# A change to a kernel

A Trainium2 kernel in raw Bass. Each change is traced through the code before it is run; then its result is given, and at the end why.

## The inputs

From the reference program:

~~~python
kernel_name = 'mk_metaformer_d2_conv_nchw256_r4_a5b920'
~~~

The reference program's inputs, by name, type and shape:

~~~text
x: float32 [16, 64, 56, 56]
L0_conv_w_l: float32 [1, 16, 3, 3, 3]
L0_conv_b_l: float32 [1]
L0_conv_w_r: float32 [1, 16, 3, 3, 3]
L0_conv_b_r: float32 [1]
L0_ffn_Wg: float32 [64, 8]
L0_ffn_bg: float32 [8]
L0_ffn_W1: float32 [8, 64, 256]
L0_ffn_b1: float32 [8, 256]
L0_ffn_W2: float32 [8, 256, 64]
L0_ffn_b2: float32 [8, 64]
L1_conv_weights: float32 [36864, 1]
L1_conv_real_scaling_factor: float32 [1, 64, 1, 1]
L1_ffn_Wr: float32 [64, 8]
L1_ffn_br: float32 [8]
L1_ffn_W1: float32 [8, 64, 128]
L1_ffn_b1: float32 [8, 128]
L1_ffn_W2: float32 [8, 128, 64]
L1_ffn_b2: float32 [8, 64]
L1_ffn_gamma: float32 [64]
L1_ffn_beta: float32 [64]
~~~

## The kernel

This version passes the check below. Parts that the changes do not touch are left out, as marked.

~~~python
from contextlib import ExitStack
import concourse.bass as bass
from concourse import mybir
F32 = mybir.dt.float32
F32R = mybir.dt.float32r
BF16 = mybir.dt.bfloat16
I32 = mybir.dt.int32
ALU = mybir.AluOpType
ACT = mybir.ActivationFunctionType
AX = mybir.AxisListType
P = 128
T, C, HH, WW = 16, 64, 56, 56
# ... lines 13 to 17 left out
TW = ROWS * WW
SUB = 4
GW = TW // SUB
HALF = 16
E = 8
H0 = 256
CH0 = H0 // P
F1 = 128
PADW = WW + 2
# ... lines 27 to 33 stand in the diff
CG = CHUNK * SUB * 2
# ... lines 35 to 41 stand in the diff
CAPACITY = float(-(-T * PIX * 5 // (4 * E)))
ROUND = 12582912.0
EPS_C, EPS_T = 1e-6, 1e-5
def build(nc, A, out):
    top = ExitStack()
    semaphores = []
    def sem(ctx, name):
        s = ctx.enter_context(nc.semaphore(name))
        semaphores.append(s)
        return s
    def sbuf(ctx, name, shape, dt=F32):
        return ctx.enter_context(nc.sbuf_tensor(name, shape, dt))
    def psum(ctx, name, shape, dt=F32):
        return ctx.enter_context(nc.psum_tensor(name, shape, dt))
    def dram(name, shape, dt=F32):
        return nc.dram_tensor(name, shape, dt).ap()
    GPART = dram("scr_gate_part", [NT, P, TW // 4])
    Z = dram("scr_gated", [NT, 4 * HALF, TW])
    XN2 = dram("scr_xn2", [DT, P, TW])
# ... lines 61 to 67 stand in the diff
    WSEL = dram("scr_wsel", [NP, 4])
    X = sbuf(top, "X", [P, NT, TW])
    CEN = sbuf(top, "centre", [P, P])
# ... lines 71 to 73 left out
    def tile(x, n):
        return x[:, bass.ds(n, 1), :].rearrange("p o w -> p (o w)")
# ... lines 76 to 79 left out
    def wait(engine, s, value):
        if not isinstance(value, int) or value > 0:
            engine.wait_ge(s, value)
    def units(engine, n):
        yield 0
        with engine.Fori(1, n) as i:
            yield i
# ... lines 87 to 92 left out
    class Norm:
        def __init__(self, ctx, tag, nx, nv, depth=2, group=0, xc=None, split=None):
# ... lines 95 to 98 left out
            if split:
                self.sq_hi = sbuf(ctx, tag + "_sq_hi", [P, depth, TW], F32R)
                self.sq_lo = sbuf(ctx, tag + "_sq_lo", [P, depth, TW], F32R)
                self.squared_hi, self.squared_lo = sem(ctx, tag + "_squared_hi"), sem(ctx, tag + "_squared_lo")
# ... lines 103 to 107 left out
            self.centred, self.squared, self.var_ready, self.seeded = (
                sem(ctx, tag + s) for s in ("_centred", "_squared", "_var_ready", "_seeded"))
            self.seed_squared, self.q_done, self.g_done, self.normed = (
                sem(ctx, tag + s) for s in ("_seed_squared", "_q_done", "_g_done", "_normed"))
# ... lines 112 to 115 left out
        def at(self, m, bufs):
# ... lines 117 to 161 left out
        def dve_newton(self, dve, n, m, eps):
            b = self.at(m, self.depth)
            dve.wait_ge(self.seed_squared, n + 1)
            dve.scalar_tensor_tensor(out=self.q[:, b], in0=self.var[:, self.at(m, self.nv), 0:TW], scalar=eps,
                                     in1=self.rr[:, b], op0=ALU.add, op1=ALU.mult).then_inc(self.q_done, 1)
            dve.wait_ge(self.q_done, n + 1)
            dve.scalar_tensor_tensor(out=self.g[:, b], in0=self.q[:, b], scalar=-3.0,
                                     in1=self.r[:, b], op0=ALU.add, op1=ALU.mult).then_inc(self.g_done, 1)
# ... lines 170 to 177 left out
    with top:
        moe0 = ExitStack()
# ... lines 180 to 185 left out
        loaded, bordered = sem(gates, "gates_loaded"), sem(gates, "gates_bordered")
        with ExitStack() as ctx:
# ... lines 188 to 195 left out
            zero_set, cleared = sem(ctx, "p1_zero"), sem(ctx, "p1_cleared")
            consts, eps_set, x_first, added = (sem(ctx, "p1_" + s) for s in ("consts", "eps", "x_first", "added"))
            x_in = [sem(ctx, f"p1_x{b}") for b in range(2)]
            part_ready, part_copied = sem(ctx, "p1_part"), sem(ctx, "p1_part_copied")
            xn_stored = [sem(ctx, f"p1_xn_stored{b}") for b in range(4)]
            gp_stored = [sem(ctx, f"p1_gp_stored{b}") for b in range(2)]
            with nc.Block() as block:
                @block.sync
                def _(sp):
# ... lines 205 to 220 left out
                    sp.dma_start(CEN[:], A["centre"]).then_inc(consts, 16)
                    sp.dma_start(AVG[:], A["average"]).then_inc(consts, 16)
                    sp.dma_start(gw[:], A["gate_w"]).then_inc(consts, 16)
# ... lines 224 to 226 left out
                    sp.dma_start(gs[:], A["gate_sel"]).then_inc(loaded, 16)
                    sp.dma_start(gbc[:], A["gate_bc"]).then_inc(loaded, 16)
                    sp.dma_start(gb[:], A["gate_b"]).then_inc(loaded, 16)
# ... lines 230 to 246 left out
                def _(pe):
                    pe.wait_ge(consts, 48)
# ... lines 249 to 326 left out
        with ExitStack() as ctx:
# ... lines 328 to 330 left out
            summed, tanhed, spread, gated, stored = (
                sem(ctx, "p2_" + s) for s in ("summed", "tanhed", "spread", "gated", "stored"))
            with nc.Block() as block:
                def store(engine, h):
                    for k in range(KT):
                        engine.wait_ge(gated, 4 * (k + 1))
# ... lines 337 to 343 left out
                def _(dve):
                    for k in range(KT):
                        for f in range(4):
                            dve.wait_ge(spread, 4 * k + f + 1)
                            dve.tensor_tensor(z[:, f, k], bps[:, (4 * k + f) % 6, 0:TW], z[:, f, k], ALU.mult).then_inc(gated, 1)
                @block.tensor
                def _(pe):
                    pe.wait_ge(loaded, 16 * (3 + NP))
                    pe.wait_ge(bordered, 4)
                    def gate_sums(i):
# ... lines 354 to 360 left out
                        mm.then_inc(summed, 1)
# ... lines 362 to 371 left out
                def _(act):
                    act.wait_ge(loaded, 16 * (3 + NP))
                    for i in range(2):
                        act.wait_ge(summed, i + 1)
                        used = GS * min(4, KT - 4 * i)
                        act.activation(gt[0:used, i], gps[0:used, i, 0:TW], ACT.Tanh, bias=gb[0:used]).then_inc(tanhed, 1)
                    store(act, 1)
# ... lines 379 to 386 stand in the diff
        ends = sbuf(moe0, "scan_ends", [GW, NCH, NPR])
        gaps = sbuf(moe0, "pair_gap", [GW, NCH * CG])
        lower = sbuf(moe0, "first_is_lower", [GW, NCH * CG])
        move = sbuf(moe0, "moved_rows", [GW, 2, 2, SUB * SUBW])
        sent, fixed = [sem(moe0, f"p4s_sent{b}") for b in range(2)], sem(moe0, "p4s_fixed")
        rows_in = [sem(moe0, f"p4s_rows{b}") for b in range(2)]
        NJ = ST // 2
# ... lines 394 to 397 left out
                .then_inc(rows_in[j % 2], 16)
        def send(pool, j, ahead):
            pool.wait_ge(rows_in[j % 2], 16 * (j // 2 + 1))
# ... lines 401 to 407 stand in the diff
            for g in range(16):
                if g == 8 and j + 1 < NJ:
                    ahead(j + 1)
                sub, im = divmod(g, 2)
                pool.indirect_dma_start(XS, bass.IndirectOffsetOnAxis(pos[:, 16 * j + g:16 * j + g + 1], 0),
                                        rows_[:, sub, ROWW * im:ROWW * im + ROWW], None).then_inc(sent[j % 2], 16)
        with ExitStack() as ctx:
# ... lines 415 to 428 left out
            lo = sbuf(ctx, "rank_lo", [GW, CG])
            code = sbuf(ctx, "rank_code", [GW, CG])
            seen = sbuf(ctx, "rank_seen", [GW, NPR, CG])
# ... lines 432 to 434 left out
            row = sbuf(ctx, "row_counts", [GW, NCH, NPR])
            nb = sbuf(ctx, "pair_blocks", [GW, 3, NPR])
            end_b = sbuf(ctx, "pair_end", [GW, NPR])
# ... lines 438 to 444 stand in the diff
            pidi = sbuf(ctx, "pair_of_block_i", [GW, 2], I32)
            rps = psum(ctx, "rows_psum", [P, 2, 512])
            dps = psum(ctx, "shift_psum", [P, 512])
            ln = Norm(ctx, "ln2", 3, 2)
            consts, prepared, shifted, added, rows_ready, raw_done, lg_done, rank_done = (
                sem(ctx, "p3_" + s) for s in ("consts", "prepared", "shifted", "added", "rows_ready", "raw", "lg_done", "rank"))
            place_done, counted, thp_done, pid_out = (sem(ctx, "p3_" + s) for s in ("place", "counted", "tanh", "pid"))
            z_in = [sem(ctx, f"p3_z{b}") for b in range(2)]
            xn_stored = [sem(ctx, f"p3_xn_stored{b}") for b in range(4)]
            raw_stored = [sem(ctx, f"p3_raw_stored{b}") for b in range(2)]
# ... lines 455 to 474 left out
            with nc.Block() as block:
                @block.sync
                def _(sp):
                    def load(n, b):
                        left, right = (0, HALF), (HALF, 2 * HALF)
                        for at, first, a, (c0, c1) in parts(n, left, right):
                            for i, m, k in runs(first):
                                sp.dma_start(win[at:at + c1 - c0, b, i:i + k], Z[m:m + k, 2 * HALF * a + c0:2 * HALF * a + c1]
                                             .rearrange("k c w -> c k w")).then_inc(z_in[b], 16)
                    sp.dma_start(sel[:], A["shift_sel"]).then_inc(consts, 16)
                    sp.dma_start(rg[:], A["rows_gate"]).then_inc(consts, 16)
# ... lines 486 to 491 stand in the diff
                    for n in range(NT + 6):
                        g = n + 3
                        if g % 4 == 0 and g < NT:
                            wait(sp, shifted, g - 4)
                            load(g, g // 4 % 2)
                        if ST <= n - 5 < NT:
                            sp.wait_ge(ln.normed, n - 4)
                            sp.dma_start(XN2[n - 5 - ST], xn[:, (n - 5) % 4]).then_inc(xn_stored[(n - 5) % 4], 16)
                        if 0 <= n - 6 < ST:
# ... lines 501 to 505 left out
                    for b in range(2):
                        sp.wait_ge(raw_stored[b], 16 * ST // 2)
# ... lines 508 to 511 left out
                def _(pool):
                    def stored_rows(j):
                        for b in range(2):
                            pool.wait_ge(raw_stored[b], 16 * (j + 1))
                    def fetch_stored(j):
# ... lines 517 to 528 stand in the diff
                        pe.matmul(dps[:, 0:TW], sel[:], win[:, n // 4 % 2, n % 4], start=True, stop=True).then_inc(shifted, 1)
                    def count_rows():
                        pe.wait_ge(place_done, COUNT_STEPS)
                        for c in range(NCH):
# ... lines 533 to 535 left out
                        for c in range(NCH):
                            mm = pe.matmul(total_of, ones[:], row[:, c], start=(c == 0), stop=(c == NCH - 1))
# ... lines 538 to 566 left out
                def _(act):
                    def copy_rows(n):
                        wait(act, lg_done, n - 1)
                        wait(act, raw_stored[n % 2], 16 * (min(n, ST) // 2))
# ... lines 571 to 577 left out
                    for n in range(NT + 5):
# ... lines 579 to 584 left out
                        if n == RANKED:
                            act.wait_ge(rank_done, RANK_STEPS * NCH)
                            act.activation(thp[:], gaps[:], ACT.Tanh, scale=0.5).then_inc(thp_done, 1)
                @block.vector
                def _(dve):
                    for e in range(E):
# ... lines 591 to 597 stand in the diff
                            k = n % CHUNK * SUB * 2
                            to = lgs[:, n // CHUNK % 2, k:k + SUB * 2, :]
                        else:
                            to = LG[:, (n - ST) * SUB * 2:(n - ST + 1) * SUB * 2, :]
                        dve.tensor_tensor(to.rearrange("p (s i) e -> p s (i e)", i=2), raw[:, n % 2, :, 2 * ROWW:],
                                          bg[:].rearrange("p (s i) e -> p s (i e)", i=2), ALU.add).then_inc(lg_done, 1)
                    def norm(n):
                        ln.dve_newton(dve, n, n, EPS_T)
                        wait(dve, rows_ready, 2 * (n - 3))
                        if n - 4 >= ST:
                            dve.wait_ge(xn_stored[n % 4], 16 * ((n - ST) // 4))
# ... lines 609 to 655 left out
                    def place_step(s):
                        if s == 0:
                            dve.wait_ge(rank_done, RANK_STEPS * NCH)
                        wait(dve, place_done, s)
                        b = s - COUNT_STEPS - WEIGHT_STEPS
                        c, t = divmod(s - BASED, 3)
                        k, v = divmod(s - PLACED, 2)
                        if s == 0:
                            ins = dve.tensor_copy(row[:, :, 0], ends[:, :, 0])
                        elif s == 1:
# ... lines 666 to 677 stand in the diff
                        elif b == 1:
                            ins = dve.tensor_scalar(nb[:, 1], nb[:, 0], ROUND, None, ALU.add)
# ... lines 680 to 739 left out
        S = sbuf(moe0, "tokens", [P, 2, TW])
        WB = sbuf(moe0, "w_bc", [P, 2, E, TW])
# ... lines 742 to 753 left out
        wps = psum(moe0, "w_psum", [P, 2, 512])
        consts, prepared, top2_done, tanh_done, transposed, copied = (
            sem(moe0, "p4_" + s) for s in ("consts", "prepared", "top2", "tanh", "transposed", "copied"))
        tok_in = [sem(moe0, f"p4_tok{b}") for b in range(2)]
        wb_in = [sem(moe0, f"p4_wb{b}") for b in range(2)]
        wt_stored = [sem(moe0, f"p4_wt_stored{b}") for b in range(2)]
        SN = E * CH0
        NU = DT // 2
# ... lines 762 to 766 left out
        def load_tokens(sp, n, b):
            sp.dma_start(S[:, b], XN2[bass.ds(n, 1)].rearrange("o p w -> (o p) w")).then_inc(tok_in[b], 16)
# ... lines 769 to 772 left out
        def store_weights(sp, u):
            for b in range(2):
                sp.wait_ge(copied, 2 * u + b + 1)
                for s in range(SUB):
                    sp.dma_start(WT[bass.ds(2 * u + b, 1), :, GW * s:GW * (s + 1)]
                                 .rearrange("o r w -> (o r) w"), wtt[32 * s:32 * s + 2 * E, b])\
                        .then_inc(wt_stored[b], 16)
        def transpose_weights(pe, u):
            pe.wait_ge(top2_done, TOP2_STEPS * (u + 1))
            wait(pe, copied, 2 * u)
# ... lines 783 to 788 left out
        def copy_weights(act, u):
            for b in range(2):
                act.wait_ge(transposed, 2 * u + 2)
                wait(act, wt_stored[b], 16 * SUB * u)
                act.activation(wtt[:, b], weights_psum(b), ACT.Copy).then_inc(copied, 1)
# ... lines 794 to 797 left out
        def top2_step(dve, u, s):
# ... lines 799 to 823 left out
            elif s in (14, 15):
                ins = dve.tensor_tensor(chosen[:, s - 14], chosen[:, s - 14],
                                        w12[:, s - 14].unsqueeze(2).broadcast_to(over), ALU.mult)
# ... lines 827 to 830 left out
        with ExitStack() as ctx:
            pr = sbuf(ctx, "weighted", [P, 2, TW])
# ... lines 833 to 843 stand in the diff
            up_done, gelu_done, down_done, weighted, summed, joined, halved = (
                sem(ctx, "p4_" + s) for s in ("up", "gelu", "down", "weighted", "summed", "joined", "halved"))
# ... lines 846 to 857 stand in the diff
            xt_psum = wps[0:C, 1, 0:BT]
            def y_psum(b):
                return yp[:, b, 0:BT]
            def back_psum(s):
# ... lines 862 to 871 stand in the diff
                for i in range(2):
                    for m in range(4):
                        step(4 * i + m, m)
                with engine.Fori(2, NB // 4 - 2) as i:
                    for m in range(4):
                        step(4 * i + m, m)
# ... lines 878 to 886 stand in the diff
                    def fetch_next(j):
                        fetch(pool, j)
# ... lines 889 to 905 stand in the diff
                        n = 2 * u + b
                        sp.wait_ge(wt_stored[b], 16 * SUB * (u + 2))
                        sp.wait_ge(up_done, SN * n + SN)
                        sp.wait_ge(weighted, E * n + E)
                        load_tokens(sp, n + 2, b)
                        load_weights(sp, n + 2, b)
                    def load_rows(n, b):
                        sp.dma_start(tkb[:, b].rearrange("p s w -> p (s w)"),
                                     XS.rearrange("(n p s) c -> n p (s c)", p=P, s=2)[bass.ds(n, 1)]
                                     .rearrange("o p w -> (o p) w")).then_inc(tk_in[b], 16)
# ... lines 916 to 919 left out
                    def step(n, m):
                        if isinstance(n, int) and n == NB:
                            return
                        if not isinstance(n, int) or n + 5 < NB:
                            sp.wait_ge(share_done, n + 2)
# ... lines 925 to 929 left out
                    sp.dma_start(w1[:], A["w1"]).then_inc(consts, 16)
                    for b in range(2):
                        load_tokens(sp, b, b)
                    sp.dma_start(b1[:], A["b1"]).then_inc(consts, 16)
# ... lines 934 to 950 stand in the diff
                    for n in range(3):
# ... lines 952 to 966 stand in the diff
                        if s == 0:
                            pe.wait_ge(tok_in[b], 16 * u + 16)
                        wait(pe, gelu_done, SN * (2 * u + b) + s - 1)
                        for j in range(2):
                            for a in range(2):
                                rows_of, half = slice(C * a, C * a + C), slice(C * j, C * j + C)
                                at = s * P + C * j
                                mm = pe.matmul(hp[half, s % 2, a, 0:TW], w1[rows_of, at:at + C], S[rows_of, b, :],
                                               start=True, stop=True)
                        mm.then_inc(up_done, 1)
                    def ups(u, b, e):
                        for c in range(CH0):
                            up(u, b, CH0 * e + c)
                    def downs(u, b, e):
                        for c in range(CH0):
# ... lines 982 to 985 left out
                            for a in range(2):
                                for r in range(2):
                                    half = slice(C * r, C * r + C)
                                    mm = pe.matmul(yp[C * a:C * a + C, r, 0:TW], w2[half, e, c, :],
                                                   hs[half, s % (2 * CH0), a, :],
# ... lines 991 to 1015 stand in the diff
                    def turn_tokens(n, m):
                        for s in range(2):
                            tr = pe.transpose(xt_psum[:, P * s:P * s + P], tkb[:, m % 4, s, 0:C], ident[:])
                        tr.then_inc(turn, 1)
# ... lines 1020 to 1029 left out
                    def block_down(n, m, c):
# ... lines 1031 to 1033 left out
                        for h in range(2):
                            at = H0 + (h * CH0 + c) * C
# ... lines 1036 to 1038 left out
                    def turn_out(n, m):
                        pe.wait_ge(ys_done, n + 1)
                        wait(pe, yo_done, 2 * n)
                        for s in range(2):
                            tr = pe.transpose(back_psum(s), ys[:, m % 2, P * s:P * s + P], ident[:])
                        tr.then_inc(back, 1)
                    def step(n, m):
                        if in_blocks(n + 2):
                            tokens_wait(n + 2, m + 2)
                        for c in range(CH0):
# ... lines 1049 to 1051 left out
                            turn_tokens(n + 2, m + 2)
                        for c in range(CH0):
                            if in_blocks(n):
# ... lines 1055 to 1079 stand in the diff
                        for k in range(4 * E):
                            e, c = divmod(k % SN, CH0)
                            act.wait_ge(up_done, 2 * SN * u + k + 1)
                            wait(act, down_done, 2 * SN * u + k + 1 - 2 * CH0)
                            act.activation(hs[:, k % (2 * CH0)], hp[:, k % 2, :, 0:TW], ACT.Gelu, bias=b1[:, e, c:c + 1])\
                                .then_inc(gelu_done, 1)
                            if k == 2 * CH0 + 1 and ahead:
                                copy_weights(act, u + 1)
                            if k == CH0 * (SLOT[GAP_STEP] + 3) - 1 and top2:
                                tanh(act, u + 2)
# ... lines 1090 to 1095 left out
                    def block_out(n, m):
                        act.wait_ge(b_down, 2 * n + 2)
                        wait(act, back, n - 1)
                        act.activation(ys[:, m % 2], y_psum(m % 2), ACT.Identity, bias=wpb[:, m % 4, PWC - 1:PWC])\
                            .then_inc(ys_done, 1)
                    def step(n, m):
                        if in_blocks(n - 1):
                            block_out(n - 1, (m - 1) % 4)
                        for c in range(CH0):
# ... lines 1105 to 1125 stand in the diff
                            n = 2 * u + b
                            x = tile(X, ST + n)
                            if e == 0:
                                dve.wait_ge(wb_in[b], 32 * u + 32)
                            dve.wait_ge(down_done, SN * n + CH0 * (e + 1))
                            wait(dve, weighted, E * n + e)
                            dve.tensor_scalar(both[:], yp[:, 0, 0:TW], b2[:, e:e + 1], None, ALU.add).then_inc(halved, 1)
                            dve.wait_ge(halved, E * n + e + 1)
                            dve.tensor_tensor(both[:], yp[:, 1, 0:TW], both[:], ALU.add).then_inc(joined, 1)
                            dve.wait_ge(joined, E * n + e + 1)
                            wait(dve, summed, E * n + e - 1)
                            dve.tensor_tensor(pr[:, e % 2], both[:], WB[:, b, e, :], ALU.mult).then_inc(weighted, 1)
                            if top2:
                                for s in range(TOP2_STEPS):
                                    if SLOT[s] == k:
                                        top2_step(dve, u + 2, s)
# ... lines 1142 to 1165 stand in the diff
                        if in_blocks(n + 2):
                            keep_tokens(n + 2, m + 2)
                        if in_blocks(n - 1):
                            weigh_rows(n - 1, (m - 1) % 4)
                    for e in range(E):
                        dve.memset(countdown[:, :, e], float(E - e)).then_inc(prepared, 1)
                    dve.memset(wst[:], 0.0).then_inc(prepared, 1)
                    dve.wait_ge(prepared, E + 1)
# ... lines 1174 to 1187 stand in the diff
        br = sbuf(tail, "b_route", [NP, 2, E])
        tie = sbuf(tail, "tie_goes_to", [NP, 2, E, E])
        gam = sbuf(tail, "gamma", [P, 1])
        bet = sbuf(tail, "beta", [P, 1])
        tail_in = sem(tail, "tail_in")
        with ExitStack() as ctx:
# ... lines 1194 to 1204 left out
            consts, signed, zeroed, pad_hi_done, pad_lo_done, conv_done, x3_done = (
                sem(ctx, "p5_" + s) for s in ("consts", "signed", "zeroed", "pad_hi", "pad_lo", "conv", "x3"))
            average_ready = sem(ctx, "p5_average")
            stored = [sem(ctx, f"p5_stored{b}") for b in range(2)]
# ... lines 1209 to 1219 left out
            with nc.Block() as block:
                @block.sync
                def _(sp):
                    sp.dma_start(cwraw[:], A["conv_w"]).then_inc(consts, 16)
                    for a in range(2):
                        sp.dma_start(sf[C * a:C * a + C, :], A["factor"]).then_inc(consts, 16)
                    for a in range(2):
                        sp.dma_start(wr[C * a:C * a + C, :], A["w_route"]).then_inc(tail_in, 16)
                        sp.dma_start(gam[C * a:C * a + C, :], A["gamma"]).then_inc(tail_in, 16)
                        sp.dma_start(bet[C * a:C * a + C, :], A["beta"]).then_inc(tail_in, 16)
# ... lines 1230 to 1241 left out
                def _(pe):
# ... lines 1243 to 1272 left out
                    pe.wait_ge(signed, 1)
# ... lines 1274 to 1279 left out
                def _(act):
# ... lines 1281 to 1295 left out
                    act.wait_ge(consts, 48)
                    act.activation(cw[:], cwraw[:], ACT.Sign).then_inc(signed, 1)
# ... lines 1298 to 1302 left out
                def _(dve):
# ... lines 1304 to 1319 left out
                    def step(n, m):
# ... lines 1321 to 1324 left out
                        dve.scalar_tensor_tensor(out=x, in0=cps[:, m % 2, 0:TW], scalar=sf[:, 0:1], in1=x,
                                                 op0=ALU.mult, op1=ALU.add).then_inc(x3_done, 1)
# ... lines 1327 to 1330 left out
                    dve.wait_ge(consts, 48)
# ... lines 1332 to 1358 left out
        with ExitStack() as ctx:
# ... lines 1360 to 1374 left out
            s_v, s_mm, s_a, s_out = (sem(ctx, "p6_" + s) for s in ("v", "mm", "a", "out"))
# ... lines 1376 to 1460 left out
        with ExitStack() as ctx:
# ... lines 1462 to 1475 left out
            hs = sbuf(ctx, "hidden1", [P, 2, 4, TW])
# ... lines 1477 to 1481 left out
            hp = psum(ctx, "hidden1_psum", [P, 2, 2, 512])
# ... lines 1483 to 1506 left out
            with nc.Block() as block:
                @block.sync
                def _(sp):
                    sp.dma_start(idr[:], IDX.rearrange("(o j) s -> o (j s)", o=1)).then_inc(idx_in, 16)
                    def load_weights(p, b):
                        chosen = [sp.value_load(idr[0:1, bass.ds(p * 4 + q, 1)], min_val=0, max_val=E - 1) for q in range(4)]
                        for s in range(2):
                            for a in range(2):
                                e = chosen[2 * a + s]
                                sp.dma_start(w1s[C * a:C * a + C, b, s],
                                             A["w1_l1"][bass.ds(e, 1)].rearrange("o c f -> (o c) f")).then_inc(w1_in[b], 16)
                        for q, e in enumerate(chosen):
# ... lines 1519 to 1523 left out
                            sp.dma_start(b2r[C * a:C * a + C, b, s:s + 1],
                                         A["b2_l1"][bass.ds(e, 1)].rearrange("o c u -> (o c) u")).then_inc(w_in[b], 16)
# ... lines 1526 to 1604 left out
                def _(act):
                    for k in range(KT):
                        act.dma_start(u[:, 0, k], XN4[k]).then_inc(tok_in[0][k], 16)
                        if k == 0:
                            act.dma_start(wse[:], WSEL.rearrange("j s -> (j s)").partition_broadcast(P)
                                          .rearrange("p (j s) -> p j s", s=4)).then_inc(consts, 16)
# ... lines 1611 to 1638 left out
                def _(pool):
                    def second(p, k):
                        pool.wait_ge(q_done, KT * p + k + 1)
                        pool.tensor_tensor(sq[:, k], sq[:, k], r[:, k], ALU.mult).then_inc(q2_done, 1)
# ... lines 1643 to 1647 left out
                def _(dve):
                    def weigh(p, b):
# ... lines 1650 to 1655 left out
                        dve.tensor_scalar(w2n[:, b], w2m[:, b], -1.0 / C, None, ALU.mult).then_inc(w2_mean, 1)
                        dve.wait_ge(b2_a, p + 1)
                        dve.scalar_tensor_tensor(out=b2s[:, b], in0=b2_psum[:, 1:2], scalar=wsh[:, bass.ds(p, 1), 1],
                                                 in1=b2t[:, b], op0=ALU.mult, op1=ALU.add).then_inc(b2_done, 1)
# ... lines 1660 to 1669 left out
                    def first(p, k):
                        dve.wait_ge(seeded, KT * p + k + 1)
                        dve.scalar_tensor_tensor(out=sq[:, k], in0=var_psum(k), scalar=EPS_T, in1=r[:, k],
                                                 op0=ALU.add, op1=ALU.mult).then_inc(q_done, 1)
                    def factor(p, b, k):
                        n, v = KT * p + k, (KT * b + k) % 2
                        dve.wait_ge(q2_done, n + 1)
                        dve.scalar_tensor_tensor(out=g[:, v], in0=sq[:, k], scalar=-3.0, in1=r[:, k],
                                                 op0=ALU.add, op1=ALU.mult).then_inc(g_done, 1)
                    def finish(p, b, k):
                        n, v = KT * p + k, (KT * b + k) % 2
                        dve.wait_ge(g_done, n + 1)
                        dve.scalar_tensor_tensor(out=nrm[:, v], in0=u[:, b, k], scalar=hgam[:, 0:1], in1=g[:, v],
                                                 op0=ALU.mult, op1=ALU.mult).then_inc(normed, 1)
# ... lines 1684 to 1699 left out
                    dve.tensor_scalar(hgam[:], gam[:], -0.5, None, ALU.mult).then_inc(scaled, 1)
                    dve.wait_ge(consts, 16)
# ... lines 1702 to 1710 left out
def kernel(**inputs):
# ... lines 1712 to 1746 left out
    for im in range(2):
        rows_gate[C * im:C * im + C, ROWW * im:ROWW * im + C] = np.eye(C)
    rows_gate[:, 2 * ROWW:] = w_gate.reshape(P, 2 * E)
    a["rows_gate"] = rows_gate
    shift_sel = zeros(2, 2, 2 * HALF, 2, C)
    for im in range(2):
        shift_sel[0, im, :, im, :2 * HALF] = np.eye(2 * HALF)
        shift_sel[1, im, :, im, :2 * HALF] = -np.eye(2 * HALF)
# ... lines 1755 to 1760 stand in the diff
    pair_w = zeros(NPR, P, PWC)
    for i, pair in enumerate(pairs):
        for h, e in enumerate(pair):
            pair_w[i, C * h:C * h + C, 0:H0] = first[e]
            pair_w[i, :, H0 + h * CH0 * C:H0 + (h + 1) * CH0 * C] = second[e].reshape(P, CH0 * C)
            pair_w[i, :, H0 + 2 * CH0 * C + h:PWC - 1:2] = v["L0_ffn_b1"][e].reshape(CH0, P).T
# ... lines 1767 to 1794 left out
~~~

## The check

Each version is built for the chip and then run in the instruction-level simulator with its race detector on. The run must end, and the outputs must be finite and agree with the reference within bounds. A version can fail by a data race, a semaphore race, a deadlock, NaN or inf, wrong values, a read of memory that it has not written, or a refusal by the build. The simulator fills memory that was never written with NaN and refuses most reads of bytes that still belong to an earlier tile.

## Change 1, to the kernel above

~~~diff
--- before.py
+++ after.py
@@ -27,7 +27,7 @@
 NQ = 4
 GM = NQ * 2 * 3
 GS = 32
-ST = 32
+ST = 40
 DT = NT - ST
 CHUNK = 8
 NCH = ST // CHUNK
@@ -35,7 +35,8 @@
 NPR = E * (E - 1) // 2
 BT = 256
 NB = -(-((ST * TW * 2 + NPR * (BT - 1)) // BT) // 4) * 4
-ROWW = C + 2
+ROWW = C + 3
+SPARE = 4 * 2 * P
 SUBW = 2 * ROWW + 2 * E
 PWC = H0 + 2 * CH0 * C + 2 * CH0 + 1
 ZF = NB * BT * ROWW // P // NT
@@ -61,7 +62,7 @@
     WT = dram("scr_wtok", [DT, 2 * E, TW])
     ROWS_OF = dram("scr_rows", [ST, GW, SUB * SUBW])
     XS = dram("scr_sorted", [NB * BT, ROWW])
-    YS = dram("scr_sorted_out", [NB * BT, C])
+    YS = dram("scr_moe_out", [SPARE + ST * GW * SUB * 2, C])
     PID = dram("scr_pair_of_block", [GW, 2], I32)
     XN4 = dram("scr_xn4", [NT, P, TW])
     IDX = dram("scr_idx", [NP, 4], I32)
@@ -379,8 +380,8 @@
         gates.close()
         LG = sbuf(moe0, "logits", [GW, DT * SUB * 2, E])
         pos = sbuf(moe0, "position", [GW, ST * SUB * 2], I32)
-        pw = sbuf(moe0, "pair_weights", [GW, ST * SUB * 2, 2])
-        hs = sbuf(moe0, "hidden", [P, 2 * CH0, 2, TW])
+        pw = sbuf(moe0, "pair_weights", [GW, ST * SUB * 2, 3])
+        hs = sbuf(moe0, "hidden", [P, 2 * CH0 + 1, 2, TW])
         onehot = hs[0:GW].rearrange("p k a w -> p (k a w)").bitcast(BF16)\
             .rearrange("p (c j g) -> p c j g", c=NCH, j=NPR)
         rank = sbuf(moe0, "rank", [GW, NCH, CG])
@@ -401,7 +402,7 @@
             rows_ = move[:, j % 2].rearrange("p t (s w) -> p (t s) w", w=SUBW)
             for im in range(2):
                 at = ROWW * im + C
-                pool.tensor_copy(rows_[:, :, at:at + 2],
+                pool.tensor_copy(rows_[:, :, at:at + 3],
                                  pw[:, 16 * j:16 * j + 16, :].rearrange("p (q i) v -> p q i v", i=2)[:, :, im])\
                     .then_inc(fixed, 1)
             pool.wait_ge(fixed, 2 * j + 2)
@@ -438,7 +439,6 @@
             beg_b = sbuf(ctx, "pair_begin", [GW, NPR])
             base = sbuf(ctx, "pair_base", [GW, NCH, NPR])
             found = sbuf(ctx, "base_found", [GW, CG])
-            signed = sbuf(ctx, "half_tanh", [GW, NCH * CG])
             thp = sbuf(ctx, "pair_tanh", [GW, NCH * CG])
             past = sbuf(ctx, "pairs_past", [GW, NPR])
             pidf = sbuf(ctx, "pair_of_block", [GW, 2])
@@ -486,6 +486,7 @@
                     sp.dma_start(bg[:].rearrange("p s e -> p (s e)"), A["b_gate"].partition_broadcast(GW))\
                         .then_inc(consts, 16)
                     sp.dma_start(code_of[:], A["pair_code"].partition_broadcast(GW)).then_inc(consts, 16)
+                    sp.dma_start(gaps[:], A["row_id"]).then_inc(consts, 16)
                     sp.dma_start(before[:], A["before"]).then_inc(consts, 16)
                     sp.dma_start(lane[:], A["lane"]).then_inc(consts, 16)
                     load(0, 0)
@@ -517,12 +518,13 @@
                         stored_rows(j)
                         fetch(pool, j)
                     fetch_stored(0)
+                    pool.wait_ge(prepared, E + 2)
                     for j in range(EARLY):
                         pool.wait_ge(place_done, BASED + 3 * (2 * j // CHUNK) + 3)
                         send(pool, j, fetch_stored)
                 @block.tensor
                 def _(pe):
-                    pe.wait_ge(consts, 96)
+                    pe.wait_ge(consts, 112)
                     def shift(n):
                         if n % 4 == 0:
                             pe.wait_ge(z_in[n // 4 % 2], loaded_by(n))
@@ -591,7 +593,9 @@
                         dve.memset(down_from[:, :, e], float(E - e)).then_inc(prepared, 1)
                     dve.memset(ones[:], 1.0).then_inc(prepared, 1)
                     dve.wait_ge(prepared, E + 1)
-                    dve.wait_ge(consts, 96)
+                    dve.wait_ge(consts, 112)
+                    dve.tensor_copy(pw[:, :, 2], gaps[:]).then_inc(prepared, 1)
+                    dve.wait_ge(prepared, E + 2)
                     def keep_logits(n):
                         dve.wait_ge(raw_done, 2 * n + 2)
                         if n < ST:
@@ -666,12 +670,12 @@
                             ins = dve.tensor_tensor(row[:, :, 1:], ends[:, :, 1:], ends[:, :, :NPR - 1], ALU.subtract)
                         elif s == 2:
                             dve.wait_ge(thp_done, 1)
-                            ins = dve.scalar_tensor_tensor(out=signed[:], in0=lower[:], scalar=-0.5, in1=thp[:],
+                            ins = dve.scalar_tensor_tensor(out=thp[:], in0=lower[:], scalar=-0.5, in1=thp[:],
                                                            op0=ALU.add, op1=ALU.mult)
                         elif s == 3:
-                            ins = dve.tensor_scalar(pw[:, :, 0], signed[:], 0.5, None, ALU.add)
+                            ins = dve.tensor_scalar(pw[:, :, 0], thp[:], 0.5, None, ALU.add)
                         elif s == 4:
-                            ins = dve.tensor_scalar(pw[:, :, 1], signed[:], -1.0, 0.5, ALU.mult, ALU.add)
+                            ins = dve.tensor_scalar(pw[:, :, 1], thp[:], -1.0, 0.5, ALU.mult, ALU.add)
                         elif b == 0:
                             dve.wait_ge(counted, 1)
                             ins = dve.tensor_scalar(nb[:, 0], total_of, 1.0 / BT, 0.5 - 0.5 / BT, ALU.mult, ALU.add)
@@ -833,11 +837,14 @@
             both = sbuf(ctx, "joined_halves", [P, TW])
             wpb = sbuf(ctx, "block_weights", [P, 4, PWC])
             tkb = sbuf(ctx, "block_rows", [P, 4, 2, ROWW])
-            xs = sbuf(ctx, "block_tokens", [P, 2, BT])
-            ys = sbuf(ctx, "block_out", [P, 2, BT])
-            share = sbuf(ctx, "block_shares", [P, 4, 2, 2])
-            part = sbuf(ctx, "block_part", [P, 2, 2, C])
-            yo = sbuf(ctx, "block_rows_out", [P, 2, 2, C])
+            share = sbuf(ctx, "block_shares", [P, 4, 2, 3])
+            spare_row = sbuf(ctx, "spare_row", [P, 4, 2])
+            row_to = sbuf(ctx, "block_row_to", [P, 4, 2], I32)
+            spare = WB[:, 0].rearrange("p e w -> p (e w)")
+            yo = spare[:, 0:8 * C].rearrange("p (b s c) -> p b s c", b=4, s=2)
+            xs = spare[:, 12 * C:12 * C + 2 * BT].rearrange("p (b t) -> p b t", b=2)
+            ys = spare[:, 12 * C + 2 * BT:12 * C + 4 * BT].rearrange("p (b t) -> p b t", b=2)
+            part = spare[:, 8 * C:12 * C].rearrange("p (b s c) -> p b s c", b=2, s=2)
             pidr = sbuf(ctx, "pair_of_block_r", [1, 2 * GW], I32)
             hp = psum(ctx, "hidden_psum", [P, 2, 2, 512])
             yp = psum(ctx, "y_psum", [P, 2, 512])
@@ -846,12 +853,10 @@
             pid_in, turned, turned_in = (sem(ctx, "p4s_" + s) for s in ("pid", "turned", "turned_added"))
             turn, share_done, xs_done, b_up, b_gelu, b_down, ys_done, back, part_done, yo_done = (
                 sem(ctx, "p4s_" + s) for s in ("turn", "share", "xs", "up", "gelu", "down", "ys", "back", "part", "yo"))
+            row_to_done = sem(ctx, "p4s_row_to")
             wp_in = [sem(ctx, f"p4s_w{b}") for b in range(4)]
             tk_in = [sem(ctx, f"p4s_tok{b}") for b in range(4)]
-            y_out = [sem(ctx, f"p4s_y{b}") for b in range(2)]
-            got = [sem(ctx, f"p4s_got{b}") for b in range(4)]
-            D1 = NU // 2
-            ONE = SUB * SUBW
+            y_out = [sem(ctx, f"p4s_y{b}") for b in range(4)]
             flat = move[:].rearrange("p b t w -> p (b t w)")
             def gathered(k):
                 return flat[:, (k % 4) * SUB * 2 * C:(k % 4 + 1) * SUB * 2 * C]
@@ -862,10 +867,15 @@
                 return wps[:, 0, P * s:P * s + P]
             def hidden(b, c, h):
                 return hs[:, CH0 * b + c, h, 0:BT]
-            def dense_before(engine, body):
-                for u in units(engine, D1 - 1):
-                    body(u)
-                body(D1 - 1)
+            def rows_done(engine):
+                for b in range(4):
+                    engine.wait_ge(y_out[b], 32 * NB // 4)
+            def load_sum(engine, k):
+                wait(engine, turned, k - 3)
+                engine.dma_start(gathered(k), YS[SPARE + GW * SUB * 2 * k:SPARE + GW * SUB * 2 * (k + 1)]
+                                 .rearrange("(p g) c -> p (g c)", p=GW)).then_inc(tk_in[k % 4], 16)
+            def turn_psum(g):
+                return hp[:, g % 4 // 2, g % 2, 0:TW]
             def in_blocks(n):
                 return not isinstance(n, int) or 0 <= n < NB
             def every_block(engine, step):
@@ -878,9 +888,6 @@
                 for m in range(8):
                     step(NB - 8 + m, m % 4)
                 step(NB, 0)
-            def turned_at(u, k, late):
-                g, r = divmod(16 * (u - D1) + k - 3 - late, 3)
-                return g if r == 0 and 0 <= g < ST - 1 else None
             with nc.Block() as block:
                 @block.gpsimd
                 def _(pool):
@@ -889,17 +896,11 @@
                     for j in range(EARLY, NJ):
                         send(pool, j, fetch_next)
                     for n in range(NB):
+                        pool.wait_ge(row_to_done, n + 1)
                         pool.wait_ge(yo_done, 2 * n + 2)
-                        pool.dma_start(YS.rearrange("(n p s) c -> n p (s c)", p=P, s=2)[n],
-                                       yo[:, n % 2].rearrange("p s c -> p (s c)")).then_inc(y_out[n % 2], 16)
-                    for b in range(2):
-                        pool.wait_ge(y_out[b], 16 * NB // 2)
-                    for k in range(ST):
-                        wait(pool, turned, k - 3)
-                        for g in range(SUB * 2):
-                            i = SUB * 2 * k + g
-                            pool.indirect_dma_start(gathered(k)[:, C * g:C * g + C], None, YS,
-                                                    bass.IndirectOffsetOnAxis(pos[:, i:i + 1], 0)).then_inc(got[k % 4], 16)
+                        for h in range(2):
+                            pool.indirect_dma_start(YS, bass.IndirectOffsetOnAxis(row_to[:, n % 4, h:h + 1], 0),
+                                                    yo[:, n % 4, h], None).then_inc(y_out[n % 4], 16)
                 @block.sync
                 def _(sp):
                     def refill(u, b):
@@ -934,17 +935,16 @@
                     sp.dma_start(ident[:], A["ident"]).then_inc(consts, 16)
                     sp.dma_start(w2[:], A["w2"]).then_inc(consts, 16)
                     sp.dma_start(b2[:], A["b2"]).then_inc(consts, 16)
+                    sp.dma_start(spare_row[:], A["spare_row"]).then_inc(consts, 16)
                     sp.dma_start(pidr[:], PID.rearrange("(o p) k -> o (p k)", o=1)).then_inc(pid_in, 16)
                     store_weights(sp, 0)
                     for b in range(2):
                         sp.wait_ge(wt_stored[b], 16 * SUB)
                         load_weights(sp, b, b)
-                    for u in units(sp, D1 - 1):
+                    for u in units(sp, NU - 1):
                         store_weights(sp, u + 1)
                         for b in range(2):
                             refill(u, b)
-                    store_weights(sp, D1)
-                    refill(D1 - 1, 0)
                     sp.wait_ge(pid_in, 16)
                     for b in range(2):
                         sp.wait_ge(sent[b], 16 * 16 * NJ // 2)
@@ -952,15 +952,13 @@
                         load_rows(n, n)
                         load_block(n, n)
                     load_rows(3, 3)
-                    refill(D1 - 1, 1)
                     sp.wait_ge(share_done, 1)
                     sp.wait_ge(turn, 1)
                     load_rows(4, 0)
                     every_block(sp, step)
-                    for u in range(D1, NU - 1):
-                        store_weights(sp, u + 1)
-                        for b in range(2):
-                            refill(u, b)
+                    rows_done(sp)
+                    for k in range(0, ST, 2):
+                        load_sum(sp, k)
                 @block.tensor
                 def _(pe):
                     def up(u, b, s):
@@ -991,25 +989,21 @@
                                                    start=(c == 0), stop=(c == CH0 - 1))
                             mm.then_inc(down_done, 1)
                     def turn_back(g):
-                        pe.wait_ge(got[g % 4], 16 * SUB * 2 * (g // 4 + 1))
-                        wait(pe, turned_in, g)
+                        pe.wait_ge(tk_in[g % 4], 16 * (NB // 4 + g // 4 + 1))
+                        wait(pe, turned_in, g - 3)
                         for s in range(SUB):
-                            tr = pe.transpose(wps[:, 1, GW * s:GW * s + GW], gathered(g)[:, 2 * C * s:2 * C * (s + 1)],
+                            tr = pe.transpose(turn_psum(g)[:, GW * s:GW * s + GW], gathered(g)[:, 2 * C * s:2 * C * (s + 1)],
                                               ident[0:GW, 0:GW])
                         tr.then_inc(turned, 1)
                     def body(u, ahead=True, last=False):
                         for k in range(2 * E):
                             if k == 1 and not last:
-                                if isinstance(u, int) and u == D1:
-                                    pe.wait_ge(yo_done, 2 * NB)
                                 transpose_weights(pe, u + 1)
                             if k + 1 < 2 * E:
                                 ups(u, (k + 1) // E, (k + 1) % E)
                             elif ahead:
                                 ups(u + 1, 0, 0)
                             downs(u, k // E, k % E)
-                            if isinstance(u, int) and u >= D1 and turned_at(u, k, 0) is not None:
-                                turn_back(turned_at(u, k, 0))
                     def tokens_wait(n, m):
                         pe.wait_ge(tk_in[m % 4], 4 * (n - m % 4) + 16)
                         wait(pe, xs_done, 2 * n)
@@ -1055,25 +1049,23 @@
                                 block_down(n, m, c)
                         if in_blocks(n - 1):
                             turn_out(n - 1, (m - 1) % 4)
-                    pe.wait_ge(consts, 80)
+                    pe.wait_ge(consts, 96)
                     ups(0, 0, 0)
                     transpose_weights(pe, 0)
-                    for u in range(D1 - 1):
+                    for u in range(NU - 1):
                         body(u)
-                    body(D1 - 1, ahead=False)
-                    pe.wait_ge(weighted, E * 2 * D1)
+                    body(NU - 1, ahead=False, last=True)
+                    pe.wait_ge(weighted, E * 2 * NU)
                     tokens_wait(0, 0)
                     turn_tokens(0, 0)
                     block_up(0, 0, 0)
                     tokens_wait(1, 1)
                     turn_tokens(1, 1)
                     block_up(0, 0, 1)
-                    pe.wait_ge(copied, 2 * (D1 + 1))
+                    pe.wait_ge(copied, 2 * NU)
                     every_block(pe, step)
-                    ups(D1, 0, 0)
-                    for u in range(D1, NU):
-                        body(u, u + 1 < NU, u + 1 == NU)
-                    turn_back(ST - 1)
+                    for g in range(ST):
+                        turn_back(g)
                 @block.scalar
                 def _(act):
                     def body(u, top2=True, ahead=True):
@@ -1105,21 +1097,25 @@
                             if in_blocks(n + 1):
                                 block_gelu(n + 1, m + 1, c)
                     tanh(act, 0)
-                    act.wait_ge(consts, 80)
+                    act.wait_ge(consts, 96)
                     copy_weights(act, 0)
                     tanh(act, 1)
-                    dense_before(act, body)
+                    for u in units(act, NU - 2):
+                        body(u)
+                    body(NU - 2, top2=False)
+                    body(NU - 1, top2=False, ahead=False)
                     for c in range(CH0):
                         block_gelu(0, 0, c)
                     every_block(act, step)
-                    for u in range(D1, NU):
-                        body(u, u + 2 < NU, u + 1 < NU)
+                    rows_done(act)
+                    for k in range(1, ST, 2):
+                        load_sum(act, k)
                 @block.vector
                 def _(dve):
                     def add_back(g):
                         dve.wait_ge(turned, g + 1)
                         x = tile(X, g)
-                        dve.tensor_tensor(x, x, wps[:, 1, 0:TW], ALU.add).then_inc(turned_in, 1)
+                        dve.tensor_tensor(x, x, turn_psum(g), ALU.add).then_inc(turned_in, 1)
                     def body(u, top2=True):
                         for k in range(2 * E):
                             b, e = divmod(k, E)
@@ -1142,24 +1138,24 @@
                             dve.wait_ge(weighted, E * n + e + 1)
                             wait(dve, summed, E * n + e)
                             dve.tensor_tensor(x, x, pr[:, e % 2], ALU.add).then_inc(summed, 1)
-                            if isinstance(u, int) and u >= D1 and turned_at(u, k, 1) is not None:
-                                add_back(turned_at(u, k, 1))
                     def keep_tokens(n, m):
                         dve.wait_ge(turn, n + 1)
                         wait(dve, b_up, 2 * (n - 1))
                         wait(dve, yo_done, 2 * (n - 3))
-                        dve.tensor_copy(share[:, m % 4], tkb[:, m % 4, :, C:C + 2]).then_inc(share_done, 1)
+                        dve.tensor_copy(share[:, m % 4], tkb[:, m % 4, :, C:C + 3]).then_inc(share_done, 1)
                         for h in range(2):
                             dve.tensor_copy(xs[C * h:C * h + C, m % 2], xt_psum).then_inc(xs_done, 1)
                     def weigh_rows(n, m):
                         dve.wait_ge(back, n + 1)
-                        wait(dve, y_out[m % 2], 8 * (n - m % 2))
+                        wait(dve, y_out[m % 4], 8 * (n - m % 4))
+                        dve.tensor_tensor(row_to[:, m % 4], share[:, m % 4, :, 2], spare_row[:, m % 4], ALU.max)\
+                            .then_inc(row_to_done, 1)
                         for s in range(2):
                             dve.tensor_scalar(part[:, m % 2, s], back_psum(s)[:, C:2 * C],
                                               share[:, m % 4, s, 1:2], None, ALU.mult).then_inc(part_done, 1)
                         for s in range(2):
                             dve.wait_ge(part_done, 2 * n + s + 1)
-                            dve.scalar_tensor_tensor(out=yo[:, m % 2, s], in0=back_psum(s)[:, 0:C],
+                            dve.scalar_tensor_tensor(out=yo[:, m % 4, s], in0=back_psum(s)[:, 0:C],
                                                      scalar=share[:, m % 4, s, 0:1], in1=part[:, m % 2, s],
                                                      op0=ALU.mult, op1=ALU.add).then_inc(yo_done, 1)
                     def step(n, m):
@@ -1174,14 +1170,17 @@
                     for u in range(2):
                         for s in range(TOP2_STEPS):
                             top2_step(dve, u, s)
-                    dve.wait_ge(consts, 80)
-                    dense_before(dve, body)
+                    dve.wait_ge(consts, 96)
+                    for u in units(dve, NU - 2):
+                        body(u)
+                    body(NU - 2, top2=False)
+                    body(NU - 1, top2=False)
+                    dve.wait_ge(summed, E * 2 * NU)
                     keep_tokens(0, 0)
                     keep_tokens(1, 1)
                     every_block(dve, step)
-                    for u in range(D1, NU):
-                        body(u, u + 2 < NU)
-                    add_back(ST - 1)
+                    for g in range(ST):
+                        add_back(g)
         moe0.close()
         tail = ExitStack()
         wr = sbuf(tail, "w_route", [P, E])
@@ -1755,6 +1754,9 @@
     a["shift_sel"] = shift_sel.reshape(P, P)
     pairs = [(x, y) for x in range(E) for y in range(x + 1, E)]
     a["pair_code"] = np.array([(E - x) * E + E - y for x, y in pairs], f)
+    a["row_id"] = (SPARE + np.arange(GW * SUB * 2).reshape(GW, 1, SUB * 2)
+                   + GW * SUB * 2 * np.arange(ST).reshape(1, ST, 1)).reshape(GW, ST * SUB * 2).astype(f)
+    a["spare_row"] = np.arange(SPARE, dtype=f).reshape(4, 2, P).transpose(2, 0, 1)
     a["lane"] = np.arange(2 * GW, dtype=f).reshape(GW, 2)
     a["before"] = np.triu(np.ones((GW, GW), f), 1)
     first, second = v["L0_ffn_W1"], v["L0_ffn_W2"].reshape(E, CH0, P, C).transpose(0, 2, 1, 3)
~~~

### Trace

1. The diff in order.
- ST goes 32→40, so DT, NCH, NB, NJ and NU follow. ROWW becomes C+3, and SPARE=1024 is new.
- YS becomes `[SPARE + ST*GW*SUB*2, C]`.
- `pw` gets a third column and `hs` a fifth slot. The Pool copy moves three columns.
- `signed` is dropped and `thp` is updated in place.
- Phase 3 loads `row_id` into `gaps`. Its consts wait goes 96→112, and `prepared` reaches E+2.
- In phase 4, `xs`, `ys`, `part` and `yo` become views of `WB[:, 0]`. `row_to`, `spare_row` and `row_to_done` are new, `y_out` goes to four, and `got` and D1 go.
- `load_sum` refills `move` from sp and act. `turn_psum` uses the four `hp` banks.
- All dense units run before the blocks. Block rows are scattered to YS and fetched back linearly.
- The host adds `row_id` and `spare_row`.

2. Constants. The 56×56 image with TW=448 gives GW=112 and NT=56. Then DT=16, NU=8, NCH=5, CG=64, NPR=28 and NJ=20. NB: (35840+7140)//256=167, rounded up to a multiple of 4 gives 168. `lane` covers 224 block numbers, above 168. ZF=168·256·67/128/56=402 exactly, so the division leaves no part of XS out of the sizing. SUBW=150, and 4·150=600 exceeds a bank's 512 floats. The old width was 592, and `raw_done, 2 * n + 2` shows two increments per tile, consistent with 300 columns each.

3. Does `onehot` still fit? It needs 5·28·64=8960 bf16 = 4480 floats. `hs` holds 5·2·448=4480 floats. The rearrangement is exact. Dense code still indexes `k % (2*CH0)`, slots 0 to 3.

4. Space. In moe0, `hs` +3584, `LG` −2048, `pos` +256, `pw` +1792, `rank`, `gaps` and `lower` +256 each, `ends` +112 and `move` +128 come to about +4.6 KB. Phase 3 loses `signed` (1024) and gains about 0.5 KB elsewhere. Phase 4 loses 6144 bytes of separate buffers. Phase 3 grows by about 4 KB. Its total cannot be formed, because its large buffers are declared in lines left out. This stays a residual risk.

5. Row ids. `gaps` is 5·64=320 wide, equal to ST·8. The DMA makes seven consts loads (sel, rg, bg, code_of, row_id, before, lane), which makes 112. DVE waits 112, copies to `pw[:, :, 2]`, then waits `prepared, E + 2`, so later DVE writes of `gaps` follow that read. The pool waits `prepared, E + 2` before any `send`. The weights write only columns 0 and 1. Any act wait on consts would be in lines left out.

6. `thp` in place: step 2 reads and writes the same elements. Steps 3 and 4 read it after `wait(dve, place_done, s)`. This closes.

7. The `send` copy. `rows_[:, :, at:at+3]` is [112,8,3] and so is the pw slice. Columns 64..66 and 131..133 lie below 134, where the logits start. The scatter then takes 67 columns, id included.

8. Id mapping. `row_id[p, 8k+g] = 1024 + 8p + g + 896k`. `load_sum(k)` reads rows 1024+896k onward as `(p g) c`, so gathered column block g is sub g//2 and image g%2. The transpose of `2*C*s : 2*C*(s+1)` puts image 0 on partitions 0..63. It matches. The largest id is 1024+35840−1=36863, inside YS and exact in fp32.

9. Padding rows. Zeroed XS rows carry id 0, and `ALU.max` with `spare_row` gives b·256+s·128+p, below 1024. For real ids the maximum is the id. Could one scatter repeat an index? Real ids are distinct and spare ids differ by p. The Trainium skill warns that repeated indices in one scatter lose writers, and none repeat here. Blocks n and n+4 share spare rows, and DVE first waits `y_out[m % 4], 8 * (n - m % 4)`, which for n=4i+m is 32i: two DMAs of 16 for every earlier block of that slot.

10. The row order within a block: `tkb` partition p holds rows 2p+s. Both the input transpose and `back_psum(s)` keep s and p, and `share[:, :, s, 2]` is the same row. `row_to` at h uses the same s.

11. `row_to` hazards. The pool waits `row_to_done, n + 1` and `yo_done, 2 * n + 2`. Slots of `row_to` and `yo` are reused only after y_out. At m=0, `weigh_rows(n-1, 3)` with n−1=4i−1 waits 8·(4i−4)=32(i−1), right. The share slot is rewritten in `keep_tokens(n)` after yo_done ≥ 2(n−3), that is block n−4 finished, and the row_to read stands before that yo on the in-order DVE. `share` itself is read after `back, n + 1`, whose PE chain waited an xs_done that follows the share copy. fp32 inputs with an I32 output are an ordinary DVE conversion.

12. Views in `WB[:, 0]`, 3584 floats: yo 0..511, part 512..767, xs 768..1279, ys 1280..1791. They are disjoint. Does any dense access still overlap? DVE waits `summed, E * 2 * NU`=128 before `keep_tokens(0, 0)`, and all WB loads were consumed through `wb_in`. Act's `ys` write follows b_down, behind xs_done. The last refill is u=6, n+2=14 and 15, before the blocks. It closes.

13. Dense counts. sp: `units(sp, NU - 1)` gives u=0..6, stores 1..7 plus 0, and refill(6) waits wt_stored 64·8, present. PE transposes 0 and 1..7. Act copies 0..7, so `copied, 2 * NU`=16 is met. top2 and tanh: 0 and 1 up front, then u+2 for u=0..5 reaches 7. `body(NU - 1, ahead=False, last=True)` issues no extra ups. The phase-4 consts loads are w1, b1, ident, w2, b2, spare_row = 96.

14. Block inputs. sp waits `sent` to 16·16·20/2=2560 each: 10 sends × 16 scatters × 16. `tk_in` gets 42 loads per slot, 672 in all.

15. Fetch back. `rows_done` waits 32·168/4=1344 on each y_out, the full count of 84 DMAs, so the YS writes have landed. Could act overwrite `move` while a send still reads it? Act has no wait on `sent`, but y_out complete implies block 0 ran, which needed sp's load issued after sp's wait on sent. The chain closes.

16. The `move` ring: 4·512=2048 of 2400 floats. Load k waits turned ≥ k−3, so transpose k−4 is done. PE waits `16 * (NB // 4 + g // 4 + 1)`: g=0 gives 688, g=39 gives 832. Even slots come from sp and odd from act, each with one load outstanding, so no partial counts mix.

17. PSUM. `turn_psum(g)` rotates over four banks, [128, 448] floats each. PE waits `turned_in, g - 3`, so g−4 has been read. DVE reads bank g after `turned, g + 1`, while PE writes another bank. Act's last reads of hp precede y_out completion. No bank collision and no cycle: load g needs turned g−3, and turn g needs load g and turned_in g−3.

18. Scheduling of rank and place steps for NCH=5 (RANKED, EARLY, BASED, PLACED) is in lines left out. The printed waits use NCH and ST symbolically.

19. Weighing. No printed line yields a fault. The riskiest new access is the reuse of `WB[:, 0]` as xs, ys, part and yo, closed by `dve.wait_ge(summed, E * 2 * NU)`. What could still fail is phase 3 space, then the unseen rank schedule. The forecast is a pass.

Verdict before the run: it passes the check (chance of passing: 79 in 100).

### Result

The version passed the check. It also gave the right result on a Trainium2 chip.

## Why change 1 passed

A near version failed with a data race:

~~~text
RaceCondition: Single-core race (core 0)
WRITE(scr_moe_out) without proper synchronization with prior op WRITE(scr_moe_out) that updates p4s_y1 to 48, but this WRITE only waited on p4s_y1 >= 32. Both are SDMA packets (numbered per (queue, engine) ring, over the whole run, in the order their producers registered them): prior is packets on SWDGE queue 0 (qPoolDynamic) engines 4,5,6,7,8,9,10,11,12,13,14,15 (#350 on engine 0); current is packets on SWDGE queue 0 (qPoolDynamic) engines 4,5,6,7,8,9,10,11,12,13,14,15 (#351 on engine 0): the two DMAs spray these bytes over their engines differently (or the simulator does not know which engin [cut]
[cut]
~~~

From that version to this one (the hunks that bear on the fault; 4 others are left out):

~~~diff
--- before.py
+++ after.py
@@ -37,4 +37,5 @@
 NB = -(-((ST * TW * 2 + NPR * (BT - 1)) // BT) // 4) * 4
 ROWW = C + 3
+SPARE = 4 * 2 * P
 SUBW = 2 * ROWW + 2 * E
 PWC = H0 + 2 * CH0 * C + 2 * CH0 + 1
@@ -62,5 +63,5 @@
     ROWS_OF = dram("scr_rows", [ST, GW, SUB * SUBW])
     XS = dram("scr_sorted", [NB * BT, ROWW])
-    YS = dram("scr_moe_out", [1 + ST * GW * SUB * 2, C])
+    YS = dram("scr_moe_out", [SPARE + ST * GW * SUB * 2, C])
     PID = dram("scr_pair_of_block", [GW, 2], I32)
     XN4 = dram("scr_xn4", [NT, P, TW])
@@ -838,4 +839,5 @@
             tkb = sbuf(ctx, "block_rows", [P, 4, 2, ROWW])
             share = sbuf(ctx, "block_shares", [P, 4, 2, 3])
+            spare_row = sbuf(ctx, "spare_row", [P, 4, 2])
             row_to = sbuf(ctx, "block_row_to", [P, 4, 2], I32)
             spare = WB[:, 0].rearrange("p e w -> p (e w)")
@@ -872,6 +873,6 @@
             def load_sum(engine, k):
                 wait(engine, turned, k - 3)
-                engine.dma_start(gathered(k), YS[1 + GW * SUB * 2 * k:1 + GW * SUB * 2 * (k + 1)]
-                                 .rearrange("(p g) c -> p (g c)", p=GW)).then_inc(got[k % 4], 16)
+                engine.dma_start(gathered(k), YS[SPARE + GW * SUB * 2 * k:SPARE + GW * SUB * 2 * (k + 1)]
+                                 .rearrange("(p g) c -> p (g c)", p=GW)).then_inc(tk_in[k % 4], 16)
             def turn_psum(g):
                 return hp[:, g % 4 // 2, g % 2, 0:TW]
@@ -935,4 +936,5 @@
                     sp.dma_start(w2[:], A["w2"]).then_inc(consts, 16)
                     sp.dma_start(b2[:], A["b2"]).then_inc(consts, 16)
+                    sp.dma_start(spare_row[:], A["spare_row"]).then_inc(consts, 16)
                     sp.dma_start(pidr[:], PID.rearrange("(o p) k -> o (p k)", o=1)).then_inc(pid_in, 16)
                     store_weights(sp, 0)
@@ -1147,5 +1149,6 @@
                         dve.wait_ge(back, n + 1)
                         wait(dve, y_out[m % 4], 8 * (n - m % 4))
-                        dve.tensor_copy(row_to[:, m % 4], share[:, m % 4, :, 2]).then_inc(row_to_done, 1)
+                        dve.tensor_tensor(row_to[:, m % 4], share[:, m % 4, :, 2], spare_row[:, m % 4], ALU.max)\
+                            .then_inc(row_to_done, 1)
                         for s in range(2):
                             dve.tensor_scalar(part[:, m % 2, s], back_psum(s)[:, C:2 * C],
@@ -1168,5 +1171,5 @@
                         for s in range(TOP2_STEPS):
                             top2_step(dve, u, s)
-                    dve.wait_ge(consts, 80)
+                    dve.wait_ge(consts, 96)
                     for u in units(dve, NU - 2):
                         body(u)
@@ -1752,6 +1755,7 @@
     pairs = [(x, y) for x in range(E) for y in range(x + 1, E)]
     a["pair_code"] = np.array([(E - x) * E + E - y for x, y in pairs], f)
-    a["row_id"] = (1 + np.arange(GW * SUB * 2).reshape(GW, 1, SUB * 2)
+    a["row_id"] = (SPARE + np.arange(GW * SUB * 2).reshape(GW, 1, SUB * 2)
                    + GW * SUB * 2 * np.arange(ST).reshape(1, ST, 1)).reshape(GW, ST * SUB * 2).astype(f)
+    a["spare_row"] = np.arange(SPARE, dtype=f).reshape(4, 2, P).transpose(2, 0, 1)
     a["lane"] = np.arange(2 * GW, dtype=f).reshape(GW, 2)
     a["before"] = np.triu(np.ones((GW, GW), f), 1)
~~~

The easiest place to break is the scatter into `YS` for padding rows. These rows of `XS` carry id 0. Nothing in the pool loop waits for one scatter's data before the next is issued, and the Trainium skill says DMAs on one queue are not ordered in their writes.

The line that holds is `dve.tensor_tensor(row_to[:, m % 4], share[:, m % 4, :, 2], spare_row[:, m % 4], ALU.max)`. With `spare_row` it sends padding to 256·b + 128·s + p, all below `SPARE` = 1024, while real ids start at 1024. The two halves of a block and any four consecutive blocks are therefore disjoint. Blocks n and n+4 share spare rows, but `wait(dve, y_out[m % 4], 8 * (n - m % 4))` stands before `row_to` is made, and the pool waits on `row_to_done`.

The near version copied id 0 straight through. Its message fits: for block 5, the wait is `p4s_y1` >= 32, half 0 raises it to 48, and half 1 follows. The pair is likely these two halves, both writing row 0. The rule comes from the message and the skill page. That version's `load_sum` began at row 1, so the clash touched a row never fetched. Harm on a chip from it is unlikely (not run).

The trace in hindsight. The forecast was right. Step 9 decided it: the spare ids b·256+s·128+p separate slots, halves and partitions, and the y_out wait orders n against n+4. It did not spell out that the two halves in flight together are disjoint, though its formula gives that. Step 19 ranked the `WB[:, 0]` views as riskiest, while the near run points at the spare rows. Recounted: 168 blocks, 4480 floats, 1344, 688 and 832 all hold. The result settles the doubts of steps 4 and 18, on phase 3 space and the rank schedule, which rested on left-out lines; it also settles the act wait on consts left open in step 5. Step 9's zeroed `XS` rows also rest on left-out lines.

To carry over. When a scatter gains padding rows, check that their targets are distinct within one DMA and across all DMAs in flight, halves of a block included, and that a completion wait covers each reuse of a spare row.
